# A change to a kernel

A Trainium2 kernel in raw Bass. Each change is traced through the code before it is run; then its result is given, and at the end why.

## The inputs

From the reference program:

~~~python
kernel_name = 'mk_macaron_d1_jaxref_r8_9536fc'
_drawn_inputs = setup_inputs
def setup_inputs(seed: int=0):
    np.random.seed(seed)
    _w = jnp.asarray
    def _L0_attn_setup():
        import jax, jax.numpy as jnp
        import numpy as np
        B, T, D, S = (8, 512, 256, 128)
        def _layernorm(x, gamma, beta, eps=1e-05):
            mu = jnp.mean(x, axis=-1, keepdims=True)
            var = jnp.var(x, axis=-1, keepdims=True)
            return (x - mu) * jax.lax.rsqrt(var + eps) * gamma + beta
        key = jax.random.key(seed)
        ks = jax.random.split(key, 9)
        sd = 0.02
        return {'x': jax.random.normal(ks[0], (B, T, D), dtype=jnp.float32), 'gamma': jnp.ones((D,), dtype=jnp.float32), 'beta': jnp.zeros((D,), dtype=jnp.float32), 'W_in': jax.random.normal(ks[1], (D, 3 * S), dtype=jnp.float32) * sd, 'b_in': jnp.zeros((3 * S,), dtype=jnp.float32), 'W_out': jax.random.normal(ks[2], (S, D), dtype=jnp.float32) * sd, 'b_out': jnp.zeros((D,), dtype=jnp.float32), 'W_skip': jax.random.normal(ks[3], (D, D), dtype=jnp.float32) * sd, 'b_skip': jnp.zeros((D,), dtype=jnp.float32)}
    _L0_attn_in = _L0_attn_setup()
    def _L0_ffn_setup():
        import jax, jax.numpy as jnp
        import numpy as np
        import math
        N_EMBD = 256
        N_HEAD = 16
        HEAD_DIM = N_EMBD // N_HEAD
        B, T = (2, 256)
        key = jax.random.key(seed)
        k1, k2, k3 = jax.random.split(key, 3)
        x = jax.random.normal(k1, (B, T, N_EMBD), dtype=jnp.float32)
        W_gate = jax.random.normal(k2, (N_HEAD, N_EMBD), dtype=jnp.float32) * 0.02
        W_qkv = jax.random.normal(k3, (3 * N_EMBD, N_EMBD), dtype=jnp.float32) * 0.02
        return {'x': x, 'W_gate': W_gate, 'W_qkv': W_qkv}
    _L0_ffn_in = _L0_ffn_setup()
    _d = {'L0_attn_x': _L0_attn_in['x'], 'L0_attn_gamma': _L0_attn_in['gamma'], 'L0_attn_beta': _L0_attn_in['beta'], 'L0_attn_W_in': _L0_attn_in['W_in'], 'L0_attn_b_in': _L0_attn_in['b_in'], 'L0_attn_W_out': _L0_attn_in['W_out'], 'L0_attn_b_out': _L0_attn_in['b_out'], 'L0_attn_W_skip': _L0_attn_in['W_skip'], 'L0_attn_b_skip': _L0_attn_in['b_skip'], 'L0_ffn_W_gate': _L0_ffn_in['W_gate'], 'L0_ffn_W_qkv': _L0_ffn_in['W_qkv']}
    _x0 = _d['L0_attn_x']
    _d['L0_attn_x'] = jax.random.normal(jax.random.fold_in(jax.random.key(seed), 1), (1, 2048, 256), dtype=_x0.dtype)
    del _x0
    return _d
def setup_inputs(seed=0):
    import zlib
    import numpy as np
    out = dict(_drawn_inputs(seed))
    spreads = {'L0_attn_gamma': (1.0, 0.6),
     'L0_attn_beta': (0.0, 0.8),
     'L0_attn_b_in': (0.0, 0.8),
     'L0_attn_b_out': (0.0, 0.1),
     'L0_attn_b_skip': (0.0, 0.1)}
    factors = {'L0_attn_W_in': 3.771,
     'L0_attn_W_out': 3.696,
     'L0_ffn_W_gate': 4.967,
     'L0_ffn_W_qkv': 4.142}
    for name, (base, spread) in spreads.items():
        noise = np.random.default_rng([zlib.crc32(name.encode()), seed]).standard_normal(out[name].shape)
        drawn = base * np.exp(spread * noise) if base else spread * noise
        out[name] = jnp.asarray(drawn.astype(out[name].dtype))
    for name, factor in factors.items():
        out[name] = (out[name] * factor).astype(out[name].dtype)
    return out
~~~

## The kernel

This version passes the check below. Parts that the changes do not touch are left out, as marked.

~~~python
import concourse.bass as bass
from concourse import mybir
from contextlib import ExitStack
T = 2048
D = 256
H = 16
HD = D // H
S = 128
P = 128
EPS = 1e-5
NT = T // P
QW = 512
NCH = T // QW
TC = QW // P
GH = 4
NG = H // GH
NU = NCH * NG
UW = GH * QW
DC = D // P
VW = 32
LAG = 2
RING = 3
TAIL = 3
SCALE = 1.0 / HD ** 0.5
NEG = -1e30
Q_PART = (0, 0, 1, 1, 2, 0)
K_PART = (0, 1, 0, 1, 0, 2)
KQ = HD * len(Q_PART)
KM = KQ + 2
def key_tiles(c):
    return TC * (c + 1)
def slots(c):
    return 2 * key_tiles(c)
def max_banks(c):
    return GH * TC * c + 1 + 2 * GH + GH // 2
def before(of, c):
    return NG * sum(of(i) for i in range(c))
KT_ALL, SLOT_ALL, MB_ALL = (before(f, NCH) for f in (key_tiles, slots, max_banks))
# ... lines 39 to 66 left out
def unit_steps(c, mc, with_row):
# ... lines 68 to 77 left out
    steps.append(("pv", n - 1, 4 * P))
    return spread(steps, 0 if mc is None else max_banks(mc), TAIL)
def ring(steps):
    return [a if kind == "max" else kind for kind, a, _ in steps if kind in ("max", "row")]
def key_tile(c, j):
    return (TC * c + j, j) if j < TC else (j - TC, 0)
def ahead(l, c, hf):
    if hf == 0:
        return l, c, LAG
    if c < NCH - 1:
        return l, c + 1, 0
    return (l + 1, 0, 0) if l == 0 else None
def pair_steps(l, c, hf, last):
    nxt = ahead(l, c, hf)
    return unit_steps(c, nxt and nxt[1], not last)
def pairs():
    return [(2 * NCH * l + 2 * c + hf, l, c, hf) for l in range(2) for c in range(NCH) for hf in range(2)]
def side_work():
    side = {b: [] for b in range(4 * NCH)}
    side[0] = [("norm", 0, 0), ("turn", 0, 0), ("norm", 0, 1), ("heads", 0, 0), ("turn", 0, 1),
               ("keys", 0, 0), ("heads", 0, 1), ("norm", 0, 2), ("keys", 0, 1)]
    side[1] += [("turn", 0, 2), ("heads", 0, 2), ("norm", 0, 3)]
    side[2] += [("keys", 0, 2)]
    side[3] += [("turn", 0, 3), ("heads", 0, 3)]
    side[3] += [("norms", 0, 0)]
    side[4] += [("keys", 0, 3)]
    for c in range(NCH):
        at = side[2 * c + 4]
        at += [("turns", 0, c)]
        if c:
            at += [("turn", 1, c - 1)]
        at += [("gates", 0, c)]
        if c < NCH - 1:
            at += [("norms", 0, c + 1)]
        if c:
            at += [("heads", 1, c - 1)]
        at += [("branch", 0, c), ("norm", 1, c)]
        if c:
            side[2 * c + 5] += [("keys", 1, c - 1)]
    last = NCH - 1
    side[2 * last + 6] += [("turn", 1, last), ("heads", 1, last)]
    side[2 * last + 7] += [("keys", 1, last)]
    return side
SIDE = side_work()
ORDER = [s for b in sorted(SIDE) for s in SIDE[b]]
def norm_number(l, c):
    n = 0
    for kind, ll, cc in ORDER:
        if kind == "norm":
            if (ll, cc) == (l, c):
                return n
            n += 1
        elif kind == "norms":
            n += 2
    raise ValueError(l, c)
def branch_number(c):
    n = 0
    for kind, _, cc in ORDER:
        if kind == "norms":
            if cc == c:
                return n
            n += 2
        n += kind == "norm"
    raise ValueError(c)
def macaron_block(nc, x, gamma, beta, w_in, b_in, w_out, b_out, w_skip, b_skip, w_gate, w_qkv, out):
    f32, bf16 = mybir.dt.float32, mybir.dt.bfloat16
    ALU, ACT, AX = mybir.AluOpType, mybir.ActivationFunctionType, mybir.AxisListType.X
    q_scratch = nc.dram_tensor("q_scratch", (2 * NCH, 3, DC, P, QW), bf16, kind="Internal").ap()
    ctx = ExitStack()
    with ctx:
        def sb(name, shape, dt=f32):
            return ctx.enter_context(nc.sbuf_tensor(name, shape, dt))
        def pb(name, shape, dt=f32):
            return ctx.enter_context(nc.psum_tensor(name, shape, dt))
        def sem(name):
            return ctx.enter_context(nc.semaphore(name))
        x_sb = sb("x_sb", [P, NT, D])
        wqkv_n = sb("wqkv_n", [P, 6, D])
        wg_n = sb("wg_n", [H, D])
        wqkv_t = sb("wqkv_t", [P, DC, 3 * D])
        wg_t = sb("wg_t", [P, DC, H])
        w_in_sb = sb("w_in_sb", [P, DC, 3 * S])
        w_skip_sb = sb("w_skip_sb", [P, DC, D])
# ... lines 161 to 177 left out
        u = sb("u", [P, TC, D])
        u1 = sb("u1", [P, TC, D])
        u2 = sb("u2", [P, TC, D])
        ut = sb("ut", [P, DC, QW])
        u2t = sb("u2t", [P, DC, QW])
        gmx = sb("gmx", [P, TC])
# ... lines 184 to 190 left out
        prod = sb("prod", [P, 2 * D])
        kv = sb("kv", [P, TC, 2 * HD])
        k_rest = sb("k_rest", [P, TC, HD])
        k_rows = sb("k_rows", [P, TC, P], bf16)
        k_tl = sb("k_tl", [P, 2, T], bf16)
        v_l = sb("v_l", [P, 2, NT, VW])
        q_part = sb("q_part", [P, 3, DC, QW], bf16)
        q_rest = sb("q_rest", [P, DC, QW])
        q_t = sb("q_t", [P, NU * UW], bf16)
        mxp = sb("mxp", [P, GH * TC, NCH])
        mxf = sb("mxf", [P, GH * TC])
        mx2 = sb("mx2", [P, 2 * GH * TC], bf16)
        m_row = sb("m_row", [2 * GH * TC, P], bf16)
        probs = sb("probs", [P, 2, GH, QW])
        o_sb = sb("o_sb", [P, QW])
        rec = sb("rec", [P, GH * TC])
        y_att = sb("y_att", [P, GH * TC, HD])
        g_xt = sb("g_xt", [P, DC, QW])
        th = sb("th", [P, QW])
        b_half = sb("b_half", [P, 1])
        alpha = sb("alpha", [P, QW])
        keep = sb("keep", [P, QW])
        inp = sb("inp", [P, QW])
        tc_sb = sb("tc_sb", [P, QW])
        hst = sb("hst", [P, 2, QW])
        y_rec = sb("y_rec", [P, QW])
        ps_s = [pb(f"ps_s{i}", [P, 2, QW]) for i in range(2)]
        ps_x = [pb(f"ps_x{i}", [P, QW]) for i in range(RING)]
        ps_o = pb("ps_o", [P, QW])
        ps_m = ps_x[2]
        ps_ob = ps_o[:, 0:QW // 2].bitcast(bf16)
        def as_rows(bank):
            return bank[0:2 * GH * TC, 0:P // 2].bitcast(bf16)
        s_xld = [sem(f"s_xld{c}") for c in range(NCH)]
        s_wld = [sem(f"s_wld{i}") for i in range(4)]
        s_const = sem("s_const")
        s_ident = sem("s_ident")
        s_wt = sem("s_wt")
        s_wte = sem("s_wte")
        s_bsum = sem("s_bsum")
        s_var = sem("s_var")
        s_std = sem("s_std")
        s_ln = sem("s_ln")
        s_tp = sem("s_tp")
        s_ta = sem("s_ta")
        s_tb = sem("s_tb")
        s_gl = sem("s_gl")
        s_gd = sem("s_gd")
        s_ge = sem("s_ge")
        s_kvp = sem("s_kvp")
        s_kvr = sem("s_kvr")
        s_kv = sem("s_kv")
        s_k1 = sem("s_k1")
        s_kr = sem("s_kr")
        s_k2 = sem("s_k2")
        s_krow = sem("s_krow")
        s_ktp = sem("s_ktp")
        s_kt = sem("s_kt")
        s_qp = sem("s_qp")
        s_q1 = sem("s_q1")
        s_qr = sem("s_qr")
        s_q2 = sem("s_q2")
        s_q3 = sem("s_q3")
# ... lines 254 to 286 left out
        def bands(c):
            return x_sb[:, TC * c:TC * c + TC, :]
        @block.sync
        def _(sp):
            def load(c):
                sp.dma_start(bands(c), x[0, c * QW:(c + 1) * QW, :].rearrange("(t p) d -> p t d", p=P))\
                    .then_inc(s_xld[c], 16)
            for c in range(NCH):
                load(c)
            sp.dma_start(w_in_sb[:, :, :], w_in.rearrange("(a p) e -> p a e", p=P)).then_inc(s_wld[1], 16)
# ... lines 297 to 305 left out
            sp.dma_start(b_skip_r[:, :], b_skip.partition_broadcast(P)).then_inc(s_wld[3], 16)
            def heads(l, c):
                n = NCH * l + c
                sp.wait_ge(s_q3, 2 * n + 2)
                sp.dma_start(q_scratch[n].rearrange("a b p t -> p a b t"), q_part[:, :, :, :])\
                    .then_inc(s_qw, 16)
                sp.wait_ge(s_qw, 16 * (n + 1))
                for r, part in enumerate(Q_PART):
                    for b in range(DC):
                        w = UW * NG // DC
                        o = c * UW * NG + b * w
                        sp.dma_start(
                            q_t[HD * r:HD * r + HD, o:o + w].rearrange("p (h t) -> p h t", t=QW),
                            q_scratch[n, part, b].rearrange("(h d) t -> d h t", d=HD),
                        ).then_inc(s_qt[r], 16)
            def rows_of_maxima(l, v):
                sp.wait_ge(s_mr, v + (NU * l + 1))
                sp.dma_start(q_t[KQ:KM, bass.ds(v * UW, UW)], m_row[:, :]).then_inc(s_md, 16)
            for b, l, c, hf in pairs():
                for kind, ll, cc in SIDE[b]:
                    if kind == "heads":
                        heads(ll, cc)
                if b == 0:
                    rows_of_maxima(0, 0)
# ... lines 330 to 335 left out
                if l == 1 and hf == 1:
                    sp.wait_ge(s_xa, 1 + NU + NG * (c + 1))
                    sp.dma_start(out[0, c * QW:(c + 1) * QW, :].rearrange("(t p) d -> p t d", p=P),
                                 bands(c)).then_inc(s_out, 16)
            sp.wait_ge(s_out, 16 * NCH)
        @block.gpsimd
        def _(pool):
            g = nc.gpsimd
            n_own = [0]
            def own(ins):
                n_own[0] += 1
                ins.then_inc(s_pch, 1)
                pool.wait_ge(s_pch, n_own[0])
# ... lines 349 to 354 left out
            def constants():
# ... lines 356 to 363 left out
                g.affine_select(out=mask_qk[:, :], in_=mask_qk[:, :], compare_op=ALU.is_ge, fill=NEG,
                                base=0, pattern=[[-1, P]], channel_multiplier=1)
                g.memset(v_l[:, :, :, HD:HD + 1], 2.0)
                g.memset(v_l[:, :, :, HD + 1:VW], 0.0).then_inc(s_const, 1)
                pool.wait_ge(s_wld[2], 48)
                g.tensor_scalar(b_half[:, :], b_in_c[:, 0:1], 0.5, None, ALU.mult)
# ... lines 370 to 373 left out
            def rstd_of(k):
                pool.wait_ge(s_var, k + 1)
                own(g.tensor_scalar(var[:, :], mv[:, :, 1], EPS, None, ALU.add))
                g.tensor_tensor(rstd[:, :], var[:, :], half[:, :], op=ALU.pow).then_inc(s_std, 1)
            def heads(l, c):
                n = NCH * l + c
                for b in range(DC):
                    pool.wait_ge(s_q2, 2 * n + b + 1)
                    g.tensor_tensor(q_part[:, 2, b, :], q_rest[:, b, :], q_part[:, 1, b, :],
                                    op=ALU.subtract).then_inc(s_q3, 1)
                pool.wait_ge(s_k1, n + 1)
                g.tensor_tensor(k_rest[:, :, :], kv[:, :, 0:HD], k_rows[:, :, 0:HD], op=ALU.subtract)\
                    .then_inc(s_kr, 1)
                pool.wait_ge(s_kr, n + 1)
                pool.wait_ge(s_k2, n + 1)
                g.tensor_tensor(k_rows[:, :, KQ - HD:KQ], k_rest[:, :, :], k_rows[:, :, HD:2 * HD],
                                op=ALU.subtract).then_inc(s_krow, 1)
# ... lines 391 to 404 left out
            def norm(l, c):
                rstd_of(norm_number(l, c))
            def norms(l, c):
                k = branch_number(c)
                rstd_of(k)
                rstd_of(k + 1)
            def turns(l, c):
                pool.wait_ge(s_ln, branch_number(c) + 1)
                g.tensor_tensor(bands(c), bands(c), b_sum[:, :].unsqueeze(1).to_broadcast([P, TC, D]),
                                op=ALU.add).then_inc(s_xb, 1)
            def gates(l, c):
                pool.wait_ge(s_al, c + 1)
                if c:
                    pool.wait_ge(s_h, c)
                g.tensor_scalar(keep[:, :], th[:, :], -0.5, 0.5, ALU.mult, ALU.add)
                g.tensor_scalar(alpha[:, :], th[:, :], 0.5, 0.5, ALU.mult, ALU.add).then_inc(s_kp, 1)
                pool.wait_ge(s_h, c + 1)
                pool.wait_ge(s_tc, c + 1)
                if c:
                    pool.wait_ge(s_rp, 2 * c)
                g.tensor_tensor(y_rec[:, :], hst[:, c % 2, :], tc_sb[:, :], op=ALU.mult).then_inc(s_yr, 1)
            work = {"norm": norm, "norms": norms, "turns": turns, "heads": heads, "gates": gates}
            for b, l, c, hf in pairs():
                for kind, ll, cc in SIDE[b]:
                    if kind in work:
                        work[kind](ll, cc)
                        if not norm_number(0, 0) and (kind, ll, cc) == ORDER[0]:
                            constants()
                with pool.Fori(0, 2) as it:
                    unit(l, c, hf, it)
        @block.scalar
        def _(act):
# ... lines 437 to 441 left out
            for r in range(6):
                act.wait_ge(s_wt, r + 1)
                a.activation(wqkv_t[:, :, r * P:(r + 1) * P],
                             ps_s[r % 2][:, :, 0:P], ACT.Copy).then_inc(s_wte, 1)
            act.wait_ge(s_wt, 7)
            a.activation(wg_t[:, :, :], ps_x[0][:, 0:DC * H].rearrange("p (a h) -> p a h", a=DC), ACT.Copy)\
                .then_inc(s_wte, 1)
            def turn(l, c):
                k = norm_number(l, c)
                n = NCH * l + c
                act.wait_ge(s_tp, k + 1)
                if n:
                    act.wait_ge(s_qp, 2 * n)
                a.activation(ut[:, 0, :], ps_s[0][:, 0, :], ACT.Copy).then_inc(s_ta, 1)
            def heads(l, c):
                n = NCH * l + c
                act.wait_ge(s_gd, n + 1)
                a.activation(ge[:, :, :], gd[:, :, :], ACT.Exp).then_inc(s_ge, 1)
                for b in range(DC):
                    act.wait_ge(s_qp, 2 * n + b + 1)
                    if b == 0 and n:
                        act.wait_ge(s_qw, 16 * n)
                    a.activation(q_part[:, 0, b, :], ps_s[1][:, b, :], ACT.Copy).then_inc(s_q1, 1)
                    act.wait_ge(s_qr, 2 * n + b + 1)
                    a.activation(q_part[:, 1, b, :], q_rest[:, b, :], ACT.Copy).then_inc(s_q2, 1)
                act.wait_ge(s_kv, n + 1)
                if n:
                    act.wait_ge(s_ktp, n)
                a.activation(v_l[:, l, TC * c:TC * c + TC, 0:HD], kv[:, :, HD:2 * HD], ACT.Copy)
                rows = k_rows[:, :, 0:KQ].rearrange("p t (g a d) -> p t g a d", g=3, a=2)
                a.activation(rows[:, :, :, 0, :], kv[:, :, 0:HD].unsqueeze(2).to_broadcast([P, TC, 3, HD]),
                             ACT.Copy).then_inc(s_k1, 1)
                act.wait_ge(s_kr, n + 1)
                a.activation(rows[:, :, 0:2, 1, :], k_rest[:, :, :].unsqueeze(2).to_broadcast([P, TC, 2, HD]),
                             ACT.Copy).then_inc(s_k2, 1)
            def keys(l, c):
                act.wait_ge(s_ktp, NCH * l + c + 1)
                a.activation(k_tl[:, l, c * QW:(c + 1) * QW], ps_ob, ACT.Copy).then_inc(s_kt, 1)
            def row(l, v, bank):
                act.wait_ge(s_mt, v + (NU * l + 2))
                act.wait_ge(s_md, 16 * v + (16 * NU * l + 16))
                a.activation(m_row[:, :], as_rows(bank), ACT.Copy).then_inc(s_mr, 1)
            def unit(l, c, hf, it, with_row):
# ... lines 485 to 487 left out
                for j in range(key_tiles(c)):
                    i = key_tile(c, j)[1]
                    for hp in range(2):
# ... lines 491 to 493 left out
                        a.activation(probs[:, j % 2, 2 * hp:2 * hp + 2, P * i:QW],
                                     ps_s[hp][:, :, P * i:QW], ACT.Exp, scale=SCALE).then_inc(s_exp, 1)
                    if j == 2 and with_row:
                        row(l, it + (NG * c + 2 * hf + 1), ps_x[uses.index("row") % RING])
                act.wait_ge(s_pv, it * key_tiles(c) + (k0 + key_tiles(c) + 2))
                a.activation(o_sb[:, :], ps_o[:, :], ACT.Copy).then_inc(s_oe, 1)
            def turns(l, c):
                k = branch_number(c)
                act.wait_ge(s_tp, k + 1)
                if c:
                    act.wait_ge(s_rp, 2 * c)
                a.activation(g_xt[:, 0, :], ps_s[0][:, 0, :], ACT.Copy).then_inc(s_ta, 1)
                act.wait_ge(s_tp, k + 2)
                if c == 0:
                    act.wait_ge(s_wld[2], 48)
                else:
                    act.wait_ge(s_gp, 3 * c)
                a.activation(u2t[:, 0, :], ps_s[1][:, 0, :], ACT.Identity, scale=gamma_c[:, 0:1],
                             bias=beta_c[:, 0:1]).then_inc(s_ta, 1)
            def gates(l, c):
                act.wait_ge(s_gp, 3 * c + 1)
                if c:
                    act.wait_ge(s_kp, c)
                else:
                    act.wait_ge(s_bsum, 1)
                a.activation(th[:, :], ps_x[0][:, :], ACT.Tanh, bias=b_half[:, 0:1], scale=0.5)\
                    .then_inc(s_al, 1)
                act.wait_ge(s_gp, 3 * c + 3)
                if c:
                    act.wait_ge(s_yr, c)
                a.activation(tc_sb[:, :], ps_m[:, :], ACT.Tanh, bias=b_in_c[:, 2:3]).then_inc(s_tc, 1)
            work = {"turn": turn, "heads": heads, "keys": keys, "turns": turns, "gates": gates}
            for b, l, c, hf in pairs():
                for kind, ll, cc in SIDE[b]:
                    if kind in work:
                        work[kind](ll, cc)
                if b == 0:
                    row(0, 0, ps_x[max_banks(0) % RING])
                if ahead(l, c, hf):
                    with act.Fori(0, 2) as it:
# ... lines 534 to 538 left out
        def _(dve):
# ... lines 540 to 543 left out
            def own(ins):
                n_own[0] += 1
                ins.then_inc(s_dch, 1)
                dve.wait_ge(s_dch, n_own[0])
            def layer_norm(k, src, dst):
                for t in range(TC):
                    last = v_.bn_stats(stats[:, t, :], src[:, t, :])
                own(last)
                for t in range(TC):
                    last = v_.bn_aggr(mv[:, t, :], stats[:, t, :])
                last.then_inc(s_var, 1)
                dve.wait_ge(s_std, k + 1)
                for t in range(TC):
                    last = v_.tensor_scalar(dst[:, t, :], src[:, t, :], mv[:, t, 0:1], rstd[:, t:t + 1],
                                            ALU.subtract, ALU.mult)
                last.then_inc(s_ln, 1)
                dve.wait_ge(s_ln, k + 1)
            def norm(l, c):
                n = NCH * l + c
                if l == 0:
                    dve.wait_ge(s_xld[c], 16)
                else:
                    dve.wait_ge(s_x2, 2 * c + 2)
                if n:
                    dve.wait_ge(s_tp, norm_number(*divmod(n - 1, NCH)) + 1)
                layer_norm(norm_number(l, c), bands(c), u)
            def turn(l, c):
                n = NCH * l + c
                dve.wait_ge(s_tp, norm_number(l, c) + 1)
                if n:
                    dve.wait_ge(s_qp, 2 * n)
                v_.tensor_copy(ut[:, 1, :], ps_s[0][:, 1, :]).then_inc(s_tb, 1)
            def heads(l, c):
                n = NCH * l + c
                dve.wait_ge(s_gl, n + 1)
                gl = ps_m[:, 0:TC * H].rearrange("p (t h) -> p t h", t=TC)
                own(v_.tensor_reduce(gmx[:, :], gl, axis=AX, op=ALU.max))
                v_.tensor_tensor(gd[:, :, :], gl, gmx[:, :].unsqueeze(2).to_broadcast([P, TC, H]),
                                 op=ALU.subtract).then_inc(s_gd, 1)
                dve.wait_ge(s_gd, n + 1)
                own(v_.scalar_tensor_tensor(cand[:, :, :], gd[:, :, :], 0.0, rank[:, :, :],
                                            ALU.is_equal, ALU.mult))
                own(v_.tensor_reduce(cmx[:, :], cand[:, :, :], axis=AX, op=ALU.max))
                own(v_.tensor_tensor(pick[:, :, 0, :], cand[:, :, :],
                                     cmx[:, :].unsqueeze(2).to_broadcast([P, TC, H]), op=ALU.is_equal))
                dve.wait_ge(s_ge, n + 1)
                own(v_.tensor_reduce(gs[:, :], ge[:, :, :], axis=AX, op=ALU.add))
                own(v_.reciprocal(top[:, :], gs[:, :]))
                own(v_.tensor_tensor(pick[:, :, 1, :], pick[:, :, 0, :],
                                     top[:, :].unsqueeze(2).to_broadcast([P, TC, H]), op=ALU.mult))
                if n:
                    dve.wait_ge(s_krow, n)
                for t in range(TC):
                    m = TC * n + t
                    dve.wait_ge(s_kvp, m + 1)
                    w = pick[:, t, :, :].rearrange("p a h -> p (a h)")
                    v_.tensor_tensor(prod[:, :].rearrange("p (g d) -> p g d", d=HD),
                                     ps_x[t % 2][:, :].rearrange("p (g d) -> p g d", d=HD),
                                     w.unsqueeze(2).to_broadcast([P, 2 * H, HD]), op=ALU.mult)\
                        .then_inc(s_kvr, 1)
                    dve.wait_ge(s_kvr, m + 1)
                    last = v_.tensor_reduce(kv[:, t, :].rearrange("p (a d) -> p a d", a=2),
                                            prod[:, :].rearrange("p (a h d) -> p a d h", a=2, h=H),
                                            axis=AX, op=ALU.add)
                    if t < TC - 1:
                        own(last)
                    else:
                        last.then_inc(s_kv, 1)
                        dve.wait_ge(s_kv, n + 1)
                    if t % 2 == 0:
                        b = t // 2
                        dve.wait_ge(s_q1, 2 * n + b + 1)
                        if n:
                            dve.wait_ge(s_q3, 2 * n)
                        v_.tensor_tensor(q_rest[:, b, :], ps_s[1][:, b, :], q_part[:, 0, b, :],
                                         op=ALU.subtract).then_inc(s_qr, 1)
            mxp_h = mxp[:, :, :].rearrange("p (h i) c -> p h i c", h=GH)
            def maxima(l, mc, mg0, it, uses):
                b0 = MB_ALL * l + before(max_banks, mc) + mg0 * max_banks(mc)
                for r, n in enumerate(uses):
                    if n == "row":
                        continue
                    dve.wait_ge(s_xmm, it * max_banks(mc) + (b0 + n + 1))
                    hh, i, _, w, _, piece = max_pieces(mc)[n][0]
                    heads = len(max_pieces(mc)[n])
                    v_.tensor_reduce(mxp_h[:, hh:hh + heads, i, piece],
                                     ps_x[r % RING][:, 0:heads * w].rearrange("p (h k) -> p h k", k=w),
                                     axis=AX, op=ALU.max).then_inc(s_xrd, 1)
            def join(l, mc, mg0, it):
                nv = NU * l + NG * mc + mg0
                b0 = MB_ALL * l + before(max_banks, mc) + mg0 * max_banks(mc)
                dve.wait_ge(s_xrd, it * max_banks(mc) + (b0 + max_banks(mc) + 2))
                v_.tensor_reduce(mxf[:, :], mxp[:, :, 0:mc + 1], axis=AX, op=ALU.max).then_inc(s_c1, 1)
                dve.wait_ge(s_c1, it + (nv + 1))
                dve.wait_ge(s_mt, it + (nv + 1))
                v_.tensor_copy(mx2[:, 0:GH * TC], mxf[:, :]).then_inc(s_c2, 1)
                dve.wait_ge(s_c2, it + (nv + 1))
                v_.tensor_tensor(mx2[:, GH * TC:], mxf[:, :], mx2[:, 0:GH * TC], op=ALU.subtract)\
                    .then_inc(s_mx, 1)
                dve.wait_ge(s_mx, it + (nv + 1))
            def unit(l, c, hf, it, last):
# ... lines 645 to 649 left out
                dve.wait_ge(s_ot, it + (un + 1))
                o = ps_o[:, :].rearrange("p (g e) -> p g e", e=VW)
                v_.reciprocal(rec[:, :], o[:, :, HD]).then_inc(s_rc, 1)
                dve.wait_ge(s_rc, it + (un + 1))
                dve.wait_ge(s_xa, it + (un + 1))
                v_.tensor_tensor(y_att[:, :, :], o[:, :, 0:HD],
                                 rec[:, :].unsqueeze(2).to_broadcast([P, GH * TC, HD]), op=ALU.mult)\
                    .then_inc(s_ya, 1)
                dve.wait_ge(s_ya, it + (un + 2))
            def norms(l, c):
                k = branch_number(c)
                dve.wait_ge(s_xa, 1 + NG * (c + 1))
                if c:
                    dve.wait_ge(s_tp, branch_number(c - 1) + 2)
                layer_norm(k, bands(c), u1)
                layer_norm(k + 1, u1, u2)
            def turns(l, c):
                k = branch_number(c)
                dve.wait_ge(s_tp, k + 1)
                if c:
                    dve.wait_ge(s_rp, 2 * c)
                v_.tensor_copy(g_xt[:, 1, :], ps_s[0][:, 1, :]).then_inc(s_tb, 1)
                dve.wait_ge(s_tp, k + 2)
                if c == 0:
                    dve.wait_ge(s_wld[2], 48)
                else:
                    dve.wait_ge(s_gp, 3 * c)
                v_.tensor_scalar(u2t[:, 1, :], ps_s[1][:, 1, :], gamma_c[:, 1:2], beta_c[:, 1:2],
                                 ALU.mult, ALU.add).then_inc(s_tb, 1)
            def gates(l, c):
                dve.wait_ge(s_kp, c + 1)
                dve.wait_ge(s_gp, 3 * c + 2)
                v_.scalar_tensor_tensor(inp[:, :], ps_x[1][:, :], b_in_c[:, 1:2], alpha[:, :],
                                        ALU.add, ALU.mult).then_inc(s_in, 1)
                dve.wait_ge(s_in, c + 1)
                h0 = hst[:, (c - 1) % 2, QW - 1:QW] if c else 0.0
                if c:
                    dve.wait_ge(s_yr, c)
                v_.tensor_tensor_scan(hst[:, c % 2, :], keep[:, :], inp[:, :], h0, ALU.mult, ALU.add)\
                    .then_inc(s_h, 1)
                dve.wait_ge(s_h, c + 1)
            def branch(l, c):
                dve.wait_ge(s_xb, c + 1)
                for i in range(2):
                    dve.wait_ge(s_rp, 2 * c + i + 1)
                    xs = x_sb[:, TC * c + 2 * i:TC * c + 2 * i + 2, :].rearrange("p t d -> p (t d)")
                    v_.tensor_tensor(xs, ps_s[0][:, i, :], xs, op=ALU.add).then_inc(s_x2, 1)
            work = {"norm": norm, "turn": turn, "heads": heads, "norms": norms, "turns": turns,
                    "gates": gates, "branch": branch}
            for b, l, c, hf in pairs():
                for kind, ll, cc in SIDE[b]:
                    if kind in work:
                        work[kind](ll, cc)
                if b == 0:
                    for g0 in range(LAG):
                        maxima(0, 0, g0, 0, range(max_banks(0)))
                        join(0, 0, g0, 0)
                if ahead(l, c, hf):
                    with dve.Fori(0, 2) as it:
                        unit(l, c, hf, it, False)
                else:
                    unit(l, c, hf, 0, False)
                    unit(l, c, hf, 1, True)
        @block.tensor
        def _(pe):
            mm, tr = nc.tensor.matmul, nc.tensor.transpose
            pe.sem_inc(s_pv, 2)
            pe.sem_inc(s_mt, 1)
            pe.wait_ge(s_ident, 1)
            pe.wait_ge(s_wld[0], 32)
            for r in range(6):
                if r >= 2:
                    pe.wait_ge(s_wte, r - 1)
                for dc in range(DC):
                    last = tr(ps_s[r % 2][:, dc, 0:P], wqkv_n[:, r, dc * P:(dc + 1) * P], ident[:, :])
                last.then_inc(s_wt, 1)
            for dc in range(DC):
                last = tr(ps_x[0][:, dc * H:(dc + 1) * H], wg_n[:, dc * P:(dc + 1) * P], ident[0:H, 0:H])
            last.then_inc(s_wt, 1)
            pe.wait_ge(s_wte, 7)
            def transpose_rows(k, src, dst):
                pe.wait_ge(s_ln, k + 1)
                if k:
                    pe.wait_ge(s_ta, k)
                    pe.wait_ge(s_tb, k)
                for dc in range(DC):
                    for t in range(TC):
                        last = tr(dst[:, dc, t * P:(t + 1) * P], src[:, t, dc * P:(dc + 1) * P], ident[:, :])
                last.then_inc(s_tp, 1)
            def turn(l, c):
                transpose_rows(norm_number(l, c), u, ps_s[0])
            def heads(l, c):
                n = NCH * l + c
                k = norm_number(l, c)
                pe.wait_ge(s_ta, k + 1)
                pe.wait_ge(s_tb, k + 1)
                if n:
                    pe.wait_ge(s_gd, n)
                for t in range(TC):
                    for dc in range(DC):
                        last = mm(ps_m[:, t * H:(t + 1) * H], ut[:, dc, t * P:(t + 1) * P], wg_t[:, dc, :],
                                  start=dc == 0, stop=dc == DC - 1)
                last.then_inc(s_gl, 1)
                for t in range(TC):
                    m = TC * n + t
                    if m >= 2:
                        pe.wait_ge(s_kvr, m - 1)
                    for dc in range(DC):
                        last = mm(ps_x[t % 2][:, :], ut[:, dc, t * P:(t + 1) * P], wqkv_t[:, dc, D:3 * D],
                                  start=dc == 0, stop=dc == DC - 1)
                    last.then_inc(s_kvp, 1)
                    if t % 2 == 0:
                        b = t // 2
                        if n:
                            pe.wait_ge(s_qr, 2 * n)
                        for dc in range(DC):
                            last = mm(ps_s[1][:, b, :], wqkv_t[:, dc, b * P:(b + 1) * P], ut[:, dc, :],
                                      start=dc == 0, stop=dc == DC - 1)
                        last.then_inc(s_qp, 1)
            def keys(l, c):
                n = NCH * l + c
                pe.wait_ge(s_krow, n + 1)
                if n:
                    pe.wait_ge(s_kt, n)
                for t in range(TC):
                    last = tr(ps_ob[:, t * P:(t + 1) * P], k_rows[:, t, :], ident_b[:, :])
                last.then_inc(s_ktp, 1)
            def max_bank(l, mc, mg0, it, n, bank):
                k_t = k_tl[:, l, :]
                for hh, i, key, w, col, piece in max_pieces(mc)[n]:
                    diag = piece == mc
                    q0 = it * UW + ((NG * mc + mg0) * UW + hh * QW + i * P)
                    last = mm(bank[:, col:col + w], q_t[0:KQ, bass.ds(q0, P)], k_t[0:KQ, key:key + w],
                              start=True, stop=not diag)
                    if diag:
                        last = mm(bank[:, col + w - P:col + w], ident_b[:, :], mask_qk[:, :],
                                  start=False, stop=True)
                last.then_inc(s_xmm, 1)
            def unit(l, c, hf, it, with_row):
                u_loc = NG * c + 2 * hf
                un = NU * l + u_loc
                s0 = SLOT_ALL * l + before(slots, c) + 2 * hf * slots(c)
                nxt = ahead(l, c, hf)
                if nxt:
                    ml, mc, mg0 = nxt
                    per = max_banks(mc)
# ... lines 796 to 803 left out
                for kind, arg, _ in steps:
                    if kind == "qk":
# ... lines 806 to 808 left out
                        for hh in range(2):
                            q0 = it * UW + (u_loc * UW + (2 * hp + hh) * QW + P * i)
                            last = mm(ps_s[hp][:, hh, P * i:QW], k_t[0:KM, kt * P:(kt + 1) * P],
                                      q_t[0:KM, bass.ds(q0, QW - P * i)], start=True, stop=True)
                        last.then_inc(s_qk, 1)
                    elif kind == "pv":
# ... lines 815 to 820 left out
                        if j == 0:
                            pe.wait_ge(s_ya, it + (un + 1))
                        for hh in range(GH):
                            last = mm(ps_o[VW * hh:VW * hh + VW, P * i:QW], v_sb[:, kt, :],
                                      probs[:, j % 2, hh, P * i:QW], start=j == 0, stop=j == key_tiles(c) - 1)
                        last.then_inc(s_pv, 1)
                    else:
                        if r < RING:
                            pe.wait_ge(s_xrd, it * per + (b0 + 2))
                        elif uses[r - RING] == "row":
                            pe.wait_ge(s_mr, it + (un + 2))
                        else:
                            pe.wait_ge(s_xrd, it * per + (b0 + uses[r - RING] + 3))
                        if kind == "row":
                            pe.wait_ge(s_mx, it + (un + 2))
                            tr(as_rows(ps_x[r % RING]), mx2[:, :], ident_b[:, :]).then_inc(s_mt, 1)
                        else:
                            max_bank(ml, mc, mg0, it, arg, ps_x[r % RING])
                        r += 1
                pe.wait_ge(s_oe, it + (un + 2))
                if with_row:
                    pe.wait_ge(s_mr, it + (un + 2))
                for i in range(TC):
                    last = tr(ps_o[:, i * P:(i + 1) * P], o_sb[:, i * P:(i + 1) * P], ident[:, :])
                last.then_inc(s_ot, 1)
            def turns(l, c):
                k = branch_number(c)
                transpose_rows(k, u1, ps_s[0])
                transpose_rows(k + 1, u2, ps_s[1])
            def gates(l, c):
                k = branch_number(c)
                pe.wait_ge(s_ta, k + 2)
                pe.wait_ge(s_tb, k + 2)
                if c == 0:
                    pe.wait_ge(s_wld[1], 48)
                for b, bank in enumerate((ps_x[0], ps_x[1], ps_m)):
                    for dc in range(DC):
                        last = mm(bank[:, :], w_in_sb[:, dc, b * S:(b + 1) * S], u2t[:, dc, :],
                                  start=dc == 0, stop=dc == DC - 1)
                    last.then_inc(s_gp, 1)
            def gates_read(c):
                pe.wait_ge(s_al, c + 1)
                pe.wait_ge(s_in, c + 1)
                pe.wait_ge(s_tc, c + 1)
            def branch(l, c):
                pe.wait_ge(s_yr, c + 1)
                for t in range(TC):
                    o = ps_s[0][:, t // 2, (t % 2) * D:(t % 2 + 1) * D]
                    mm(o, y_rec[:, t * P:(t + 1) * P], w_out_sb[:, :], start=True, stop=False)
                    mm(o, g_xt[:, 0, t * P:(t + 1) * P], w_skip_sb[:, 0, :], start=False, stop=False)
                    last = mm(o, g_xt[:, 1, t * P:(t + 1) * P], w_skip_sb[:, 1, :], start=False, stop=True)
                    if t % 2:
                        last.then_inc(s_rp, 1)
            def leave(kind, l, c):
                n = NCH * l + c
                if kind in ("turn", "turns"):
                    k = norm_number(l, c) if kind == "turn" else branch_number(c) + 1
                    pe.wait_ge(s_ta, k + 1)
                    pe.wait_ge(s_tb, k + 1)
                elif kind == "heads":
                    pe.wait_ge(s_gd, n + 1)
                    pe.wait_ge(s_kvr, TC * (n + 1))
                    pe.wait_ge(s_qr, 2 * (n + 1))
                elif kind == "keys":
                    pe.wait_ge(s_kt, n + 1)
                elif kind == "gates":
                    gates_read(c)
                elif kind == "branch":
                    pe.wait_ge(s_x2, 2 * c + 2)
            work = {"turn": turn, "heads": heads, "keys": keys, "turns": turns, "gates": gates,
                    "branch": branch}
            for b, l, c, hf in pairs():
                if any(kind in work for kind, _, _ in SIDE[b]) and b:
                    un = NU * l + NG * c + 2 * hf
                    s0 = SLOT_ALL * l + before(slots, c) + 2 * hf * slots(c)
                    pe.wait_ge(s_exp, s0 + 2)
                    if any(kind == "keys" for kind, _, _ in SIDE[b]):
                        pe.wait_ge(s_ya, un + 1)
                    nxt = ahead(l, c, hf)
                    if nxt:
                        ml, mc, mg0 = nxt
                        pe.wait_ge(s_xrd, MB_ALL * ml + before(max_banks, mc) + mg0 * max_banks(mc) + 2)
                done = []
                for kind, ll, cc in SIDE[b]:
                    if kind in work:
                        if kind == "heads":
                            for k2, _, c2 in done:
                                if k2 == "gates":
                                    gates_read(c2)
                        work[kind](ll, cc)
                        done.append((kind, ll, cc))
                for kind, ll, cc in done:
                    leave(kind, ll, cc)
                nxt = ahead(l, c, hf)
                if b == 0:
                    for r in range(len(Q_PART)):
                        pe.wait_ge(s_qt[r], 16 * DC)
                    for g0 in range(LAG):
                        for n in range(max_banks(0)):
                            pe.wait_ge(s_xrd, g0 * max_banks(0) + 2 + max(0, n + 1 - RING))
                            max_bank(0, 0, g0, 0, n, ps_x[n % RING])
                    pe.wait_ge(s_mx, 1)
                    pe.wait_ge(s_xrd, LAG * max_banks(0) + 2)
                    tr(as_rows(ps_x[max_banks(0) % RING]), mx2[:, :], ident_b[:, :]).then_inc(s_mt, 1)
                    pe.wait_ge(s_mr, 1)
                if nxt and nxt[2] == 0:
                    n = NCH * nxt[0] + nxt[1]
                    pe.wait_ge(s_kt, n + 1)
                    for r in range(len(Q_PART)):
# ... lines 930 to 936 left out
_INS = ['L0_attn_x', 'L0_attn_gamma', 'L0_attn_beta', 'L0_attn_W_in', 'L0_attn_b_in', 'L0_attn_W_out',
        'L0_attn_b_out', 'L0_attn_W_skip', 'L0_attn_b_skip', 'L0_ffn_W_gate', 'L0_ffn_W_qkv']
_OUTS = [((1, T, D), 'float32')]
def kernel(**inputs):
# ... lines 941 to 946 left out
    for name in _INS:
        a = _np.ascontiguousarray(inputs[name])
        arrays[f"in_{name}_dram"] = a
        args.append(nc.dram_tensor(f"in_{name}_dram", a.shape, _mybir.dt.from_np(a.dtype), kind="ExternalInput").ap())
    for i, (shape, dtype) in enumerate(_OUTS):
        dt = _mybir.dt.from_np(_np.dtype(dtype))
        args.append(nc.dram_tensor(f"out_{i}_dram", shape, dt, kind="ExternalOutput").ap())
    macaron_block(nc, *args)
    r = _run(nc, [arrays], core_ids=[0])
    got = tuple(r.results[0][f"out_{i}_dram"] for i in range(len(_OUTS)))
    return got[0]
~~~

## The check

Each version is built for the chip and then run in the instruction-level simulator with its race detector on. The run must end, and the outputs must be finite and agree with the reference within bounds. A version can fail by a data race, a semaphore race, a deadlock, NaN or inf, wrong values, a read of memory that it has not written, or a refusal by the build. The simulator fills memory that was never written with NaN and refuses most reads of bytes that still belong to an earlier tile.

## Change 1, to the kernel above

~~~diff
--- before.py
+++ after.py
@@ -219,6 +219,9 @@
         ps_o = pb("ps_o", [P, QW])
         ps_m = ps_x[2]
         ps_ob = ps_o[:, 0:QW // 2].bitcast(bf16)
+        gate_logits = ps_o[:, QW // 2:QW // 2 + TC * H]
+        def gate_bank(t):
+            return gate_logits[:, t * H:(t + 1) * H]
         def as_rows(bank):
             return bank[0:2 * GH * TC, 0:P // 2].bitcast(bf16)
         s_xld = [sem(f"s_xld{c}") for c in range(NCH)]
@@ -576,7 +579,7 @@
             def heads(l, c):
                 n = NCH * l + c
                 dve.wait_ge(s_gl, n + 1)
-                gl = ps_m[:, 0:TC * H].rearrange("p (t h) -> p t h", t=TC)
+                gl = gate_logits.rearrange("p (t h) -> p t h", t=TC)
                 own(v_.tensor_reduce(gmx[:, :], gl, axis=AX, op=ALU.max))
                 v_.tensor_tensor(gd[:, :, :], gl, gmx[:, :].unsqueeze(2).to_broadcast([P, TC, H]),
                                  op=ALU.subtract).then_inc(s_gd, 1)
@@ -598,7 +601,7 @@
                     dve.wait_ge(s_kvp, m + 1)
                     w = pick[:, t, :, :].rearrange("p a h -> p (a h)")
                     v_.tensor_tensor(prod[:, :].rearrange("p (g d) -> p g d", d=HD),
-                                     ps_x[t % 2][:, :].rearrange("p (g d) -> p g d", d=HD),
+                                     ps_x[m % RING][:, :].rearrange("p (g d) -> p g d", d=HD),
                                      w.unsqueeze(2).to_broadcast([P, 2 * H, HD]), op=ALU.mult)\
                         .then_inc(s_kvr, 1)
                     dve.wait_ge(s_kvr, m + 1)
@@ -746,26 +749,29 @@
                 if n:
                     pe.wait_ge(s_gd, n)
                 for t in range(TC):
+                    if t == TC - 1:
+                        for b in range(DC):
+                            if n:
+                                pe.wait_ge(s_qr, 2 * n)
+                            for dc in range(DC):
+                                last = mm(ps_s[1][:, b, :], wqkv_t[:, dc, b * P:(b + 1) * P], ut[:, dc, :],
+                                          start=dc == 0, stop=dc == DC - 1)
+                            last.then_inc(s_qp, 1)
+                    m = TC * n + t
+                    if m >= RING:
+                        pe.wait_ge(s_kvr, m - RING + 1)
                     for dc in range(DC):
-                        last = mm(ps_m[:, t * H:(t + 1) * H], ut[:, dc, t * P:(t + 1) * P], wg_t[:, dc, :],
-                                  start=dc == 0, stop=dc == DC - 1)
-                last.then_inc(s_gl, 1)
-                for t in range(TC):
-                    m = TC * n + t
-                    if m >= 2:
-                        pe.wait_ge(s_kvr, m - 1)
-                    for dc in range(DC):
-                        last = mm(ps_x[t % 2][:, :], ut[:, dc, t * P:(t + 1) * P], wqkv_t[:, dc, D:3 * D],
+                        rows = ut[:, dc, t * P:(t + 1) * P]
+                        if t < TC - 1:
+                            logit = mm(gate_bank(t), rows, wg_t[:, dc, :], start=dc == 0, stop=dc == DC - 1)
+                        last = mm(ps_x[m % RING][:, :], rows, wqkv_t[:, dc, D:3 * D],
                                   start=dc == 0, stop=dc == DC - 1)
                     last.then_inc(s_kvp, 1)
-                    if t % 2 == 0:
-                        b = t // 2
-                        if n:
-                            pe.wait_ge(s_qr, 2 * n)
+                    if t == TC - 2:
                         for dc in range(DC):
-                            last = mm(ps_s[1][:, b, :], wqkv_t[:, dc, b * P:(b + 1) * P], ut[:, dc, :],
-                                      start=dc == 0, stop=dc == DC - 1)
-                        last.then_inc(s_qp, 1)
+                            logit = mm(gate_bank(TC - 1), ut[:, dc, (TC - 1) * P:TC * P], wg_t[:, dc, :],
+                                       start=dc == 0, stop=dc == DC - 1)
+                        logit.then_inc(s_gl, 1)
             def keys(l, c):
                 n = NCH * l + c
                 pe.wait_ge(s_krow, n + 1)
@@ -894,7 +900,7 @@
                     un = NU * l + NG * c + 2 * hf
                     s0 = SLOT_ALL * l + before(slots, c) + 2 * hf * slots(c)
                     pe.wait_ge(s_exp, s0 + 2)
-                    if any(kind == "keys" for kind, _, _ in SIDE[b]):
+                    if any(kind in ("keys", "heads") for kind, _, _ in SIDE[b]):
                         pe.wait_ge(s_ya, un + 1)
                     nxt = ahead(l, c, hf)
                     if nxt:
~~~

### Trace

1. Hunks in order.
   - Names: `gate_logits` is `ps_o` fp32 columns 256 to 319 (QW//2 = 256, TC*H = 64). `gate_bank(t)` is 16 of them.
   - DVE `heads`: `gl` moves from `ps_m` (which is `ps_x[2]`) to `gate_logits`.
   - DVE `heads`: the product reads `ps_x[m % RING]` instead of `ps_x[t % 2]`.
   - PE `heads`: gate and kv matmuls are interleaved. Both q matmuls (`ps_s[1]`, `s_qp`) move ahead of kv t=3. `s_gl` is raised after kv t=2. The kv wait becomes `s_kvr >= m - 2` for m >= 3.
   - PE block entry: the `s_ya` wait now also covers blocks with "heads".

2. Names and operands. `gate_logits` ends at column 319 of 512, inside the single 2 KiB bank of `ps_o`. PE writes PSUM in fp32 and DVE reads one PSUM tensor per instruction, so both are legal. `ps_ob` is `ps_o[:, 0:QW // 2].bitcast(bf16)`, bytes 0 to 1023 of that bank; the logits take bytes 1024 to 1279. The bytes are disjoint but the bank is the same.

3. Do the interleaved groups destroy each other's sums? For t=0 the order is gate dc=0 (start), kv dc=0, gate dc=1 (stop), kv dc=1. The kv matmuls go to an `ps_x` bank. The Trainium skill's PSUM page says a starting matmul clears the written-bits of its whole bank but not the data. The next start in `ps_o` is gate t=1, after gate t=0 has added dc=1, so each closed group keeps its data. Gate t=3 comes after kv t=2, when gate t=2 is closed. All four groups are complete when `logit.then_inc(s_gl, 1)` fires. The sums hold.

4. Does the kv ring reuse a bank early? With n=0: m=0,1,2 take banks 0,1,2 and m=3 takes bank 0 after `s_kvr >= 1`, the read of m=0. With n=1: m=4 takes bank 1 after `s_kvr >= 2`, the read of m=1; m=7 takes bank 1 after `s_kvr >= 5`, the read of m=4. At n=7, m=31 takes bank 1 after 29, the read of m=28. DVE uses the same m. The ring is consistent.

5. Is `ps_x[2]` free on entry? Gates write it as `ps_m`, and `gates_read` waits `s_al`, `s_in` and `s_tc` before a later heads in the same block. The maxima are covered by the block-entry `s_xrd` wait, the row bank by the unit's `s_mr` wait when it carries a row. After heads, `leave` waits `s_kvr >= TC * (n + 1)`. Setup used `ps_x[0]` and ends at `s_wte >= 7`. This closes.

6. Can moving q late make a cycle? DVE at t=0 consumes kv m=4n, raises `s_kvr`, then waits `s_q1 >= 2n+1`. ACT needs `s_gd` and `s_qp >= 2n+1`. PE reaches q after t=2, whose wait is `s_kvr >= 4n`, met by the previous heads. The q matmuls stand before the t=3 wait `s_kvr >= 4n+1`, and need only `s_qr >= 2n`, also previous. `s_gl` comes before q as well. Thus q is issued without needing the DVE read that waits for it. No cycle.

7. Is `ut` overwritten while kv t=3 still reads it, since `s_qp` is now full earlier? `turn` on ACT and DVE also waits `s_tp`, incremented by PE transposes that come after heads in PE order. The tensor-engine page states that matmuls complete in program order, so kv t=3 is finished. Closed by `act.wait_ge(s_tp, k + 1)` and its DVE twin.

8. Who else uses `ps_o` around heads when b > 0? Units write it, ACT copies it, PE transposes back into it, DVE reads it and raises `s_ya`. The changed entry wait `s_ya >= un + 1` covers those reads; the loop's own `s_ya` wait of it + un + 2 after its increment shows an offset of one. The initial increment is in left-out lines. On the way out, `leave` for heads waits `s_gd >= n + 1`, after both DVE reads of `gl`. These sides close.

9. Who uses `ps_o` inside one side block? Keys does: `tr(ps_ob[:, ...], k_rows...)` raises `s_ktp`, and ACT then reads all of `ps_ob` and raises `s_kt`. Keys after heads is ordered: it waits `s_krow >= n+1`, downstream of that heads' `s_gd`. What about heads after keys? Block 0 is norm 0, turn 0, norm 1, heads 0, turn 1, keys 0, heads 1, norm 2, keys 1. There keys 0 precedes heads 1.

10. Run PE there. Keys 0: wait `s_krow >= 1`, four transposes, `s_ktp` = 1. Heads 1 (n=1, k=1): `s_ta >= 2` and `s_tb >= 2`. These come from turn 1, which stands before keys 0 on ACT, so they say nothing about ACT's keys copy. Then `s_gd >= 1`, from heads 0, already met. Then m=4: `s_kvr >= 2`, already met, since `s_krow` required all of kv 0. Next issues `mm(gate_bank(0), ...)` into `ps_o`.

11. ACT meanwhile: `act.wait_ge(s_ktp, 1)`, then `a.activation(k_tl..., ps_ob, ACT.Copy).then_inc(s_kt, 1)`. Does PE wait `s_kt >= 1` before the gate matmul? `leave("keys")` does, but the leave loop runs only after every item of the block. Keys 1 has `s_kt >= 1`, after heads 1. The inner `done` scan looks only for "gates". The changed entry wait is under `and b`, and concerns units. Nothing orders the pair.

12. Do disjoint bytes excuse it? The PSUM page says a TensorE write and a ScalarE read of one bank and quadrant at once collide even on disjoint columns, and asks for semaphores by bank. Both span all 128 partitions. The old logits sat in `ps_x[2]`, another bank, so this pair is new. The PE gate write follows the transposes at once, just when `s_ktp` releases the 512-column ACT copy. DVE's `gl` read of heads 1 is unordered against that copy too.

13. Do other blocks repeat it? Block 4 has keys (0,3) but no heads; blocks 2, 7, 9, 11 and 13 hold keys without heads. Only block 0 has keys then heads, and it is met early.

14. Weighing: sums, ring, q order and unit hand-over close. The one open fault is the `ps_o` bank shared by ACT's `ps_ob` copy and PE's gate matmuls of heads 1, with no `s_kt` wait between. The forecast is a PSUM bank conflict; the remaining doubt is whether the detector treats disjoint columns of one bank as a conflict.

Verdict before the run: it fails with a data race (chance of passing: 17 in 100).

### Result

The version failed with a data race.

~~~text
PsumBankConflict: PSUM bank conflict (core 0): Activation READ(ps_o) and the earlier PE WRITE(ps_o) both use PSUM bank 7, partitions 0-31, and nothing orders them: the earlier instruction is PE instruction #63 and engine Activation is only synchronized with PE instructions through #54.
Prior Instruction I-7399 :  PE Matmult wait:S[s_kvr]>=4 out=[dt.float32@ps_o_set+288:[[512, 128], [1, 16]]] in=[dt.float32@wg_t_set:[[32, 128], [1, 16]], dt.float32@ut_set+256:[[1024, 128], [1, 128]]] start_tensor_calc=True stop_tensor_calc=False tile_size=(128, 128) tile_position=(0, 0) 
Current Instruction I-1521 : ACT Activation wait:S[s_ktp]>=1 out=[dt.bfloat16@k_tl_set:[[4096, 128], [1, 512]]] in=[dt.bfloat16@ps_o_set:[[1024, 128], [1, 512]], 0, 1, 0] func=ActivationFunctionType.Copy  update:S[s_kt]++1
~~~

## Trying a fix

Step 11 found it. `ps_o_set+288` is `gate_bank(2)` of heads 1, whose `S[s_kvr]>=4` is m - RING + 1 at m = 6. I-1521 is the keys 0 copy raising `s_kt`. Heads n must wait for `s_kt` n, since keys n - 1 always precedes it.

~~~diff
--- before.py
+++ after.py
@@ -749,4 +749,5 @@
                 if n:
                     pe.wait_ge(s_gd, n)
+                    pe.wait_ge(s_kt, n)
                 for t in range(TC):
                     if t == TC - 1:
~~~

PE now starts heads n only after ACT's copy of keys n - 1. DVE's read of `gate_logits` follows through `s_gl`, so that pair is ordered too. The copy needs only `s_ktp` and earlier work on ACT, so no cycle appears; later `s_kt` increments follow the counted one. Ring, sums and unit hand-over count correctly. The remaining risk lies in left-out unit lines or a fault in later blocks that the first stop hid. Chance of passing: 88 in 100.

The patched version passed the check.

The pass confirms that one `s_kt` wait in PE's `heads` orders the pair; the patched version was not run on a chip. It cures the fault. For n = 1 it gives up overlap between ACT's copy of keys 0 and the matmuls of heads 1, and keeps the change's logits, ring and q order. For larger n, `leave` has already waited for that count. No other printed place needs mending.

## Why change 1 failed

The deciding rule, in the message and the Trainium skill's PSUM page, is that accesses of different engines must be ordered by bank and quadrant, not by address. In the original kernel `ps_m`, which is `ps_x[2]`, kept the logits out of the bank that keys uses.

The skill page says overlapping accesses raise `PSUM_COLLISION` and corrupt reads, so on a chip the key copy could read wrong data where they overlap; not run.

The trace in hindsight. Steps 9 to 12 decided it, and they hold. Step 7's premise that `s_qp` is now full earlier is false, and so is step 1's wording that both q matmuls move ahead of kv t=3: the original already issued both before kv t=3, the second right after kv t=2. Step 7's conclusion stands.

The result settles step 14's doubt: disjoint columns of one bank do conflict. The message reports the gate matmul of t = 2 rather than the first one, t = 0, which has the same missing order.

Step 12's further pair, DVE's `gl` read against ACT's copy, was not named by the message. The patched version orders it as well: PE waits for `s_kt` before the gate matmuls, and DVE waits for the `s_gl` that follows them. Step 8 noted that the initial `s_ya` increment lies in left-out lines; the finding does not rest on it.

To carry over. When a PSUM result moves into unused columns of a bank that other instructions use, list every read and write of that bank, on the same quadrants, in the real block order. For each one on a different engine from a new write or read, find a wait that orders the two, whichever comes first. A wait placed at the end of the block does not order work inside it.
